# A change to a kernel

A Trainium2 kernel in raw Bass. Each change is traced through the code before it is run; then its result is given, and at the end why.

## The inputs

From the reference program:

~~~python
kernel_name = 'mk_seq_postln_d1_jaxref_r4_10acc4'
_drawn_inputs = setup_inputs
def setup_inputs(seed: int=0):
    np.random.seed(seed)
    _w = jnp.asarray
    def _L0_attn_setup():
        import jax, jax.numpy as jnp
        import numpy as np
        D_MODEL = 256
        D_STATE = 16
        D_CONV = 4
        EXPAND = 2
        D_INNER = EXPAND * D_MODEL
        DT_RANK = D_MODEL // 16
        BATCH = 4
        SEQ = 512
        key = jax.random.key(seed)
        ks = jax.random.split(key, 9)
        s = lambda k, shape, sc: jax.random.normal(k, shape, jnp.float32) * sc
        x = s(ks[0], (BATCH, SEQ, D_MODEL), 1.0)
        W_in = s(ks[1], (2 * D_INNER, D_MODEL), D_MODEL ** (-0.5))
        conv_w = s(ks[2], (D_INNER, D_CONV), D_CONV ** (-0.5))
        conv_b = s(ks[3], (D_INNER,), 0.02)
        W_xproj = s(ks[4], (DT_RANK + 2 * D_STATE, D_INNER), D_INNER ** (-0.5))
        W_dt = s(ks[5], (D_INNER, DT_RANK), DT_RANK ** (-0.5))
        b_dt = jax.random.uniform(ks[6], (D_INNER,), jnp.float32, -4.0, -1.0)
        A_log = jnp.log(jnp.tile(jnp.arange(1, D_STATE + 1, dtype=jnp.float32), (D_INNER, 1)))
        D_skip = jnp.ones((D_INNER,), jnp.float32)
        W_out = s(ks[7], (D_MODEL, D_INNER), D_INNER ** (-0.5))
        return dict(x=x, W_in=W_in, conv_w=conv_w, conv_b=conv_b, W_xproj=W_xproj, W_dt=W_dt, b_dt=b_dt, A_log=A_log, D_skip=D_skip, W_out=W_out)
    _L0_attn_in = _L0_attn_setup()
    def _L0_ffn_setup():
        import jax, jax.numpy as jnp
        import numpy as np
        DIM = 256
        HIDDEN = 768
        SCALE = 1.0 / 127.0
        def _dequant(w_int, dtype):
            return w_int.astype(dtype) * jnp.asarray(SCALE, dtype)
        key = jax.random.key(seed)
        k_x, k_g, k_u, k_d = jax.random.split(key, 4)
        x = jax.random.normal(k_x, (4, 512, DIM), dtype=jnp.float32)
        w_gate = jax.random.randint(k_g, (HIDDEN, DIM), -127, 128, dtype=jnp.int32)
        w_up = jax.random.randint(k_u, (HIDDEN, DIM), -127, 128, dtype=jnp.int32)
        w_down = jax.random.randint(k_d, (DIM, HIDDEN), -127, 128, dtype=jnp.int32)
        return {'x': x, 'w_gate': w_gate, 'w_up': w_up, 'w_down': w_down}
    _L0_ffn_in = _L0_ffn_setup()
    _d = {'L0_attn_x': _L0_attn_in['x'], 'L0_attn_W_in': _L0_attn_in['W_in'], 'L0_attn_conv_w': _L0_attn_in['conv_w'], 'L0_attn_conv_b': _L0_attn_in['conv_b'], 'L0_attn_W_xproj': _L0_attn_in['W_xproj'], 'L0_attn_W_dt': _L0_attn_in['W_dt'], 'L0_attn_b_dt': _L0_attn_in['b_dt'], 'L0_attn_A_log': _L0_attn_in['A_log'], 'L0_attn_D_skip': _L0_attn_in['D_skip'], 'L0_attn_W_out': _L0_attn_in['W_out'], 'L0_ffn_w_gate': _L0_ffn_in['w_gate'], 'L0_ffn_w_up': _L0_ffn_in['w_up'], 'L0_ffn_w_down': _L0_ffn_in['w_down']}
    _x0 = _d['L0_attn_x']
    _d['L0_attn_x'] = jax.random.normal(jax.random.fold_in(jax.random.key(seed), 1), (8, 1024, 256), dtype=_x0.dtype)
    del _x0
    return _d
def setup_inputs(seed=0):
    import zlib
    import numpy as np
    out = dict(_drawn_inputs(seed))
    spreads = {'L0_attn_D_skip': (1.0, 0.2)}
    factors = {'L0_attn_conv_b': 4.852}
    for name, (base, spread) in spreads.items():
        noise = np.random.default_rng([zlib.crc32(name.encode()), seed]).standard_normal(out[name].shape)
        drawn = base * np.exp(spread * noise) if base else spread * noise
        out[name] = jnp.asarray(drawn.astype(out[name].dtype))
    for name, factor in factors.items():
        out[name] = (out[name] * factor).astype(out[name].dtype)
    return out
~~~

## The kernel

This version passes the check below. Parts that the changes do not touch are left out, as marked.

~~~python
from contextlib import ExitStack
import concourse.bass as bass
from concourse import mybir
P = 128
T = 512
TB = T // P
TS = 32
DM = 256
DI = 512
CB = DI // P
N = 16
R = 16
KW = 4
HD = 768
HB = HD // P
DH = DM // P
EPS = 1e-5
QUADS = CB * N // 4
STEPS = CB * N
EXP_LN_SET = "natural_log_exp_and_others"
ALU = mybir.AluOpType
ACT = mybir.ActivationFunctionType
# ... lines 23 to 49 stand in the diff
    ("side", 0), ("decay", 0), ("hT", 0), ("decay", 1), ("hT", 1), ("side", 1), ("decay", 2), ("side", 2),
    ("decay", 3), ("side", 3),
    ("u", 0), ("u", 1), ("hT", 2), ("u", 2), ("u", 3), ("hT", 3), ("sz", 0), ("sz", 1), ("hT", 4),
    ("sz", 2), ("sz", 3), ("decay", 4), ("side", 4), ("decay", 5), ("hT", 5), ("side", 5),
    ("decay", 6), ("hT", 6), ("side", 6), ("decay", 7), ("hT", 7), ("side", 7),
# ... lines 55 to 73 stand in the diff
    def __add__(self, d):
        return Chunk(self.row, self.half + d)
    @property
    def parity(self):
        return self.half % 2
    def count(self, per, i):
        return self.row * (2 * per) + (self.half * per + i)
    def tokens(self):
        return self.row * (2 * T) + self.half * T
def wait(eng, sem, value):
    if not isinstance(value, int) or value > 0:
        eng.wait_ge(sem, value)
# ... lines 86 to 92 left out
def mamba_ffn(nc, x, xT, W_inT, conv_w, conv_b, W_xT, W_dtT, b_dt, A_log, D_skip, W_outT,
              w_gT, w_uT, w_dT, out):
    ROWS = x.shape[0] // (2 * T)
    bc_dram = nc.dram_tensor("bc_scratch", [2 * N, T], F32, kind="Internal").ap()
    with ExitStack() as ctx:
        def sb(name, shape, dt=F32):
            return ctx.enter_context(nc.sbuf_tensor(name, shape, dt))
        def pb(name):
            return ctx.enter_context(nc.psum_tensor(name, [P, 512], F32))
        def sem(name):
            return ctx.enter_context(nc.semaphore(name))
        w_in = sb("w_in", [P, DH, 2 * DI])
        w_x = sb("w_x", [P, CB, R + 2 * N])
        w_dt = sb("w_dt", [R, DI])
        w_out = sb("w_out", [P, CB, DM])
        w_g = sb("w_g", [P, DH, HD])
        w_u = sb("w_u", [P, DH, HD])
        w_d = sb("w_d", [P, HB, DM])
        cw = sb("cw", [P, CB, KW])
        cbias = sb("cbias", [P, CB])
        bdt = sb("bdt", [P, CB])
# ... lines 114 to 120 stand in the diff
        spare = sb("spare", [P, 1])
        xt = sb("xt", [P, 2, DH, T])
        res = sb("res", [P, TB, DM])
        xi = sb("xi", [P, 2, KW - 1 + T])
        hist = sb("hist", [P, CB, KW - 1])
        acc = sb("acc", [P, CB, T])
# ... lines 127 to 133 stand in the diff
        dbl = sb("dbl", [R + 2 * N, T])
        drive = sb("drive", [P, 4, 2, T])
# ... lines 136 to 142 stand in the diff
        var = sb("var", [P, 2, TB])
        rstd = sb("rstd", [P, 2, TB])
        decay = [pb(f"decay{i}") for i in range(3)]
        tp = [pb(f"tp{i}") for i in range(2)]
        yb = pb("yb")
        bx = pb("bx")
        by = pb("by")
        l_in = sem("l_in"); l_cv = sem("l_cv"); l_w = sem("l_w"); l_xt = [sem("l_xt0"), sem("l_xt1")]; l_res = sem("l_res")
# ... lines 151 to 167 stand in the diff
            (cbias[:, :], conv_b),
        ]
        loads = [
# ... lines 171 to 174 left out
            (dsk[:, :], D_skip),
            (w_out[:, :, :], W_outT.rearrange("(a p) n -> p a n", p=P)),
            (w_g[:, :, :].bitcast(I32), w_gT.rearrange("(a p) n -> p a n", p=P)),
            (w_u[:, :, :].bitcast(I32), w_uT.rearrange("(a p) n -> p a n", p=P)),
# ... lines 179 to 185 stand in the diff
            def load_xt(k):
                eng.dma_start(xt[:, k.parity, :, :],
                              xT[:, bass.ds(k.tokens(), T)].rearrange("(a p) t -> p a t", p=P))\
                   .then_inc(l_xt[k.parity], 16)
# ... lines 190 to 213 left out
            def chunk(k, tail, head, more, late=True):
# ... lines 215 to 220 left out
                if more:
                    if tail:
                        wait(eng, p_up, k.count(6, 0))
                    else:
                        wait(eng, p_z, k.count(4, 4))
                    load_xt(k + 2)
                if head:
                    for g in range(4):
                        wait(eng, g_dr, k.count(32, 24 + 2 * g + 2))
# ... lines 230 to 248 left out
            kl = Chunk(ROWS - 1, 1)
# ... lines 250 to 252 left out
            eng.wait_ge(st_out, 2 * ROWS * 16)
        @block.gpsimd
        def _(eng):
            def drive_unit(k, j):
                cb, n = j // 8, 2 * (j % 8)
                wait(eng, v_h, k.count(STEPS, 2 * (j - 4) + 2))
# ... lines 259 to 262 left out
                src = dtu[:, cb, :].rearrange("p (o t) -> p o t", o=1).to_broadcast([P, 2, T])
                nc.gpsimd.tensor_tensor(drive[:, j % 4, :, :], src, b_all[:, n:n + 2, :],
                                        ALU.mult).then_inc(g_dr, 1)
            def diagonals(k, g):
                if g == 0:
                    wait(eng, l_c, k.count(16 * N, 16 * N))
                wait(eng, p_y, k.count(64, -64 + 4 * (12 + g) + 4))
# ... lines 270 to 275 stand in the diff
                  .then_inc(g_n[norm], 1)
                eng.wait_ge(g_n[norm], k.count(2, 1))
                nc.gpsimd.tensor_tensor(rstd[:, norm, :], var[:, norm, :], half_neg[:, :], ALU.pow)\
                  .then_inc(g_n[norm], 1)
            def chunk(k, tail, head, late=True, first=False):
                for q in range(QUADS):
                    drive_unit(k, 2 * q)
                    drive_unit(k, 2 * q + 1)
# ... lines 284 to 292 stand in the diff
                    if q in (14, 15) and head:
                        diagonals(k + 1, q - 14)
            nc.gpsimd.memset(ident[:, :], 0.0).then_inc(g_set, 1)
            nc.gpsimd.memset(half_neg[:, :], -0.5).then_inc(g_set, 1)
            nc.gpsimd.memset(eps[:, :], EPS).then_inc(g_set, 1)
            nc.gpsimd.memset(of_token[:, :], 1.0).then_inc(g_set, 1)
            eng.wait_ge(g_set, 4)
            nc.gpsimd.affine_select(out=ident[:, :], in_=ident[:, :], compare_op=ALU.not_equal, fill=1.0,
                                    base=0, pattern=[[-1, P]], channel_multiplier=1).then_inc(g_set, 1)
            eng.wait_ge(g_set, 5)
            for base, sign in ((0, 1), (3, -1)):
                nc.gpsimd.affine_select(out=of_token[:, :], in_=of_token[:, :], compare_op=ALU.is_ge,
                                        fill=0.0, base=base, pattern=[[-4 * sign, TS]],
                                        channel_multiplier=sign).then_inc(g_set, 1)
                eng.wait_ge(g_set, 6 if sign > 0 else 7)
            for half in range(2):
                chunk(Chunk(0, half), half == 1, True, False, half == 0)
            with eng.Fori(1, ROWS - 1) as row:
                for half in range(2):
                    chunk(Chunk(row, half), True, True)
# ... lines 313 to 318 stand in the diff
        def _(eng):
            act = nc.scalar.activation
            def decay_step(k, i):
                cb, n = i // N, i % N
                wait(eng, v_h, k.count(STEPS, decay_before(k.parity, i) + 1))
# ... lines 324 to 327 left out
            def evacuate(k, g):
                wait(eng, p_t, k.count(64, g + 1))
                wait(eng, p_y, k.count(64, g - 3))
                act(hT[:, g % 4, :], tp[g % 2][:, :], ACT.Copy).then_inc(a_ev, 1)
            def copy_xi(k, cb, bank=bx):
                wait(eng, p_xi, k.count(4, cb + 1))
                if cb >= 2:
                    wait(eng, v_conv, k.count(24, 6 * (cb - 1)))
# ... lines 336 to 352 stand in the diff
                for b in range(2):
                    act(dbl[:, b * T // 2:(b + 1) * T // 2], bx[b * P // 2:b * P // 2 + R + 2 * N, 0:T // 2],
                        ACT.Copy).then_inc(a_dbl, 1)
            def softplus_log(k, half):
                tmp = xi[:, :, 0:T]
                wait(eng, v_mn, k.count(2, half + 1))
# ... lines 359 to 374 stand in the diff
                    if what == "z":
                        copy_z(k, i)
                    if what == "xproj" and head:
                        copy_dbl(k + 1)
                    if what == "log" and head:
# ... lines 380 to 387 stand in the diff
                        tanh_gate(k + -1, i)
            def decays(k, q, j, head):
# ... lines 390 to 392 left out
                elif head:
# ... lines 394 to 399 left out
            def silu_quads(k, q, tail, head):
                for step in SILU_ORDER:
                    what, i = step
                    if what == "decay":
                        decays(k, q + i // 4, i % 4, head)
# ... lines 405 to 411 stand in the diff
                        silu_z(k, i)
            def chunk(k, tail, head, first=False):
                q = 0
                while q < QUADS:
                    if q == SILU_QUAD:
                        silu_quads(k, q, tail, head)
                        q += 2
                        continue
# ... lines 420 to 426 stand in the diff
                copy_xi(k0, cb, (bx, by)[cb % 2])
            for cb in range(CB):
# ... lines 429 to 432 left out
            act(a_neg[:, :, :], a_neg[:, :, :], ACT.Exp).then_inc(a_set, 1)
            softplus_log(k0, 0)
            eng.wait_ge(v_set, SETUP_V)
# ... lines 436 to 438 left out
            for half in range(2):
                chunk(Chunk(0, half), half == 1, True, half == 0)
            with eng.Fori(1, ROWS - 1) as row:
                for half in range(2):
                    chunk(Chunk(row, half), True, True)
            for half in range(2):
                chunk(Chunk(ROWS - 1, half), True, half == 0)
# ... lines 446 to 453 stand in the diff
                tanh_gate(kl, m)
        @block.vector
        def _(eng):
            tt, ts, stt = nc.vector.tensor_tensor, nc.vector.tensor_scalar, nc.vector.scalar_tensor_tensor
            def scan(k, i):
                q = i // 4
                wait(eng, a_da, k.count(STEPS, i + 1))
                if i % 2 == 0:
                    wait(eng, g_dr, k.count(32, i // 2 + 1))
# ... lines 463 to 465 left out
                if k.parity:
                    start = state[:, i:i + 1]
                    if i == 0:
                        eng.wait_ge(v_st, k.count(QUADS // 2, QUADS // 2))
                elif i % 4 == 0 and q >= 2:
                    eng.wait_ge(v_st, k.count(QUADS // 2, q - 1))
                nc.vector.tensor_tensor_scan(h[:, q % 2, :, i % 4], decay[decay_bank(k.parity, i)][:, :],
                                             drive[:, (i // 2) % 4, i % 2, :], start, ALU.mult, ALU.add)\
                  .then_inc(v_h, 1)
# ... lines 475 to 488 stand in the diff
                if part == 0:
                    wait(eng, v_conv, k.count(24, done))
                    wait(eng, v_dtu, k.count(2, 0))
                    if k.parity:
                        nc.vector.tensor_copy(xi[:, s, 0:KW - 1], hist[:, cb, :]).then_inc(v_conv, 1)
                    else:
                        nc.vector.memset(xi[:, s, 0:KW - 1], 0.0).then_inc(v_conv, 1)
                    wait(eng, a_xi, k.count(4, cb + 1))
                    wait(eng, a_u, k.count(4, 0))
                    eng.wait_ge(v_conv, k.count(24, done + 1))
                    nc.vector.tensor_copy(hist[:, cb, :], xi[:, s, T:T + KW - 1])\
                      .then_inc(v_conv, 1)
                    ts(acc[:, cb, :], xi[:, s, 3:3 + T], cw[:, cb, 3:4], cbias[:, cb:cb + 1],
                       ALU.mult, ALU.add).then_inc(v_conv, 1)
# ... lines 503 to 505 left out
                for tap in taps:
                    eng.wait_ge(v_conv, k.count(24, done + 5 - tap))
                    stt(acc[:, cb, :], xi[:, s, tap:tap + T], cw[:, cb, tap:tap + 1], acc[:, cb, :],
                        ALU.mult, ALU.add).then_inc(v_conv, 1)
            def add_bias(k, cb, bank=bx):
                wait(eng, p_dt, k.count(4, cb + 1))
                if cb == 0:
                    wait(eng, a_u, k.count(4, 4))
                ts(acc[:, cb, :], bank[:, :], bdt[:, cb:cb + 1], None, ALU.add).then_inc(v_xb, 1)
            def clamp(k, half):
# ... lines 516 to 518 left out
                else:
                    eng.wait_ge(v_conv, k.count(24, 24))
                ts(xi[:, :, 0:T], acc[:, 2 * half:2 * half + 2, :], 40.0, None, ALU.min).then_inc(v_mn, 1)
            def dt_half(k, half):
# ... lines 523 to 525 left out
                tt(dt[:, two, :], acc[:, two, :], xi[:, :, 0:T], ALU.max).then_inc(v_dt, 1)
                eng.wait_ge(v_dt, k.count(2, half + 1))
                wait(eng, a_u, k.count(4, 4))
                wait(eng, g_dr, k.count(32, -32 + 16 * (half + 1)))
                tt(dtu[:, two, :], dt[:, two, :], u[:, k.parity, two, :], ALU.mult).then_inc(v_dtu, 1)
            def add_and_stats(k, tb, norm, ready, bank, done, stat):
                wait(eng, ready, k.count(4, tb + 1))
                if norm == 0 and tb == 0:
                    wait(eng, l_res, k.count(16, 16))
                tt(res[:, tb, :], bank[:, 0:DM], res[:, tb, :], ALU.add).then_inc(done, 1)
                eng.wait_ge(done, k.count(4, tb + 1))
                nc.vector.bn_stats(stats[:, norm, tb, :], res[:, tb, :]).then_inc(stat, 1)
                eng.wait_ge(stat, k.count(8, 2 * tb + 1))
                nc.vector.memset(spare[:, :], 0.0)
                nc.vector.bn_aggr(mv[:, norm, tb, :], stats[:, norm, tb, :]).then_inc(stat, 1)
            def normalise(k, norm, done):
                wait(eng, g_n[norm], k.count(2, 2))
                for tb in range(TB):
                    ts(res[:, tb, :], res[:, tb, :], mv[:, norm, tb, 0:1], rstd[:, norm, tb:tb + 1],
                       ALU.subtract, ALU.mult).then_inc(done, 1)
            def gate_silu(k, m):
                wait(eng, a_th, k.count(6, m + 1))
                stt(hid[:, m, :], hid[:, m, :], 1.0, bx[:, :], ALU.add, ALU.mult).then_inc(v_gs, 1)
            def hidden(k, m):
                wait(eng, p_up, k.count(6, m + 1))
                eng.wait_ge(v_gs, k.count(6, m + 1))
                tt(hid[:, m, :], by[:, :], hid[:, m, :], ALU.mult).then_inc(v_hid, 1)
            def side(k, q, j, tail, head, first, late):
                for what, i, *part in DVE_SIDE.get((q, j), []):
                    if what == "dt_half":
                        if i == 1:
                            dt_half(k, 1)
                        elif head:
# ... lines 559 to 569 stand in the diff
                        clamp(k + 1, i)
                    if what == "r1" and tail:
                        add_and_stats(k + -1, i, 0, p_out, by, v_r1, v_s1)
                    if what == "norm1" and tail:
                        normalise(k + -1, 0, v_x1)
                    if what == "gs" and tail:
                        gate_silu(k + -1, i)
# ... lines 577 to 583 stand in the diff
                for q in range(QUADS):
                    for j in range(4):
                        scan(k, 4 * q + j)
                        side(k, q, j, tail, head, first, late)
                    if not k.parity:
# ... lines 589 to 591 left out
            for cb in range(CB):
                conv(k0, cb, 0)
                conv(k0, cb, 1)
            eng.wait_ge(l_w, ALL_LOADED)
            for w, s in ((w_g, 1.0 / 127.0), (w_u, 1.0 / 127.0)):
# ... lines 597 to 605 stand in the diff
                add_bias(k0, cb, (bx, by)[cb % 2])
            clamp(k0, 0)
            dt_half(k0, 0)
            clamp(k0, 1)
            for half in range(2):
                chunk(Chunk(0, half), half == 1, True, half == 0, False)
            with eng.Fori(1, ROWS - 1) as row:
                for half in range(2):
                    chunk(Chunk(row, half), True, True)
            for half in range(2):
# ... lines 616 to 622 stand in the diff
            for m in range(HB):
# ... lines 624 to 630 stand in the diff
            mm = nc.tensor.matmul
            def transposes(k, g):
                q, f = g // 4, g % 4
                if f == 0:
                    wait(eng, v_h, k.count(STEPS, 4 * q + 4))
                wait(eng, a_ev, k.count(64, g - 1))
                for b in range(4):
                    t0 = (4 * f + b) * TS
# ... lines 639 to 660 stand in the diff
                for i, (lhsT, rhs) in enumerate(pairs):
                    last = mm(bank, lhsT, rhs, start=i == 0, stop=i == len(pairs) - 1)
                last.then_inc(done, 1)
            def in_xi(k, cb, tail_before, banks=(bx,)):
                if cb < len(banks):
                    wait(eng, l_xt[k.parity], k.row * 16 + (k.half // 2 + 1) * 16)
                    if tail_before:
                        wait(eng, v_r2, k.count(4, -8))
                    else:
                        wait(eng, v_xb, k.count(4, 0))
                else:
# ... lines 672 to 685 stand in the diff
                wait(eng, a_xi, k.count(4, 4))
                wait(eng, a_u, k.count(4, 4))
                for c in range(CB):
                    for b in range(2):
                        last = mm(bx[b * P // 2:b * P // 2 + R + 2 * N, 0:T // 2], w_x[:, c, :],
                                  u[:, k.parity, c, b * T // 2:(b + 1) * T // 2],
                                  start=c == 0, stop=c == CB - 1)
                last.then_inc(p_x, 1)
            def dt_proj(k, cb, banks=(bx,)):
                if cb < len(banks):
                    wait(eng, a_dbl, k.count(2, 2))
# ... lines 697 to 718 stand in the diff
                    wait(eng, v_x1, k.count(4, 4))
                else:
                    wait(eng, a_x1T, k.count(2, 1))
                for tb in range(TB):
                    last = nc.tensor.transpose(by[:, tb * P:(tb + 1) * P],
                                               res[:, tb, dh * P:(dh + 1) * P], ident[:, :])
                last.then_inc(p_x1T, 1)
            def gate_up(k, m, weight, bank, done):
                x1 = xt[:, (k.parity + 1) % 2, :, :]
                product(bank[:, :], [(weight[:, d, m * P:(m + 1) * P], x1[:, d, :])
                                     for d in range(DH)], done)
            def gate(k, m, before):
                if m == 0:
                    wait(eng, a_x1T, k.count(2, 2))
                    wait(eng, *before)
# ... lines 734 to 764 stand in the diff
                        turn_x1(k + -1, i)
# ... lines 766 to 774 stand in the diff
                        g = 4 * (q - 1) + j
                        if g >= 0:
# ... lines 777 to 783 stand in the diff
                            sum_states(k + -1, 63 + g)
            eng.wait_ge(l_in, 16)
            k0 = Chunk(0, 0)
            for cb in range(CB):
                in_xi(k0, cb, False, (bx, by))
# ... lines 789 to 792 left out
            eng.wait_ge(g_set, 5)
            eng.wait_ge(v_set, SETUP_V)
            for half in range(2):
                chunk(Chunk(0, half), half == 1, True, half == 0, half == 1)
            with eng.Fori(1, ROWS - 1) as row:
                for half in range(2):
                    chunk(Chunk(row, half), True, True)
            for half in range(2):
                chunk(Chunk(ROWS - 1, half), True, half == 0)
            kl = Chunk(ROWS - 1, 1)
            for g in range(60, 64):
# ... lines 804 to 820 stand in the diff
    import numpy as np
    import concourse.bacc as bacc
    from concourse.bass_utils import run_bass_kernel_spmd
    def columns(v):
        return np.asarray(v).reshape(-1, P).T
    x = np.ascontiguousarray(L0_attn_x).reshape(-1, DM)
# ... lines 827 to 840 left out
~~~

## The check

Each version is built for the chip and then run in the instruction-level simulator with its race detector on. The run must end, and the outputs must be finite and agree with the reference within bounds. A version can fail by a data race, a semaphore race, a deadlock, NaN or inf, wrong values, a read of memory that it has not written, or a refusal by the build. The simulator fills memory that was never written with NaN and refuses most reads of bytes that still belong to an earlier tile.

## Change 1, to the kernel above

~~~diff
--- before.py
+++ after.py
@@ -23,27 +23,26 @@
 F32 = mybir.dt.float32
 I32 = mybir.dt.int32
 PE_SIDE = {
-    (0, 0): [("xi", 0)], (0, 1): [("gT", 0)], (0, 2): [("xi", 1)], (0, 3): [("gT", 1)],
-    (1, 0): [("xi", 2)], (1, 1): [("gT", 2)], (1, 2): [("xi", 3)], (1, 3): [("gT", 3)],
-    (2, 0): [("z", 0)], (2, 1): [("out", 0)], (2, 3): [("z", 1)],
-    (3, 0): [("out", 1)], (3, 1): [("z", 2)], (3, 3): [("z", 3)],
-    (4, 0): [("out", 2)], (4, 2): [("out", 3)], (5, 1): [("xproj", 0)],
+    (0, 0): [("xi", 0)], (0, 2): [("xi", 1)], (1, 0): [("xi", 2)], (1, 2): [("xi", 3)],
+    (1, 3): [("turn", 3)], (2, 0): [("z", 0)], (2, 2): [("z", 1)],
+    (2, 3): [("out", 0)], (3, 1): [("z", 2)], (3, 3): [("out", 1)], (4, 0): [("z", 3)],
+    (4, 2): [("out", 2)], (5, 0): [("out", 3)], (5, 1): [("xproj", 0)],
     (5, 3): [("x1T", 0)], (6, 0): [("dt", 0)], (6, 1): [("dt", 1), ("x1T", 1)],
-    (6, 2): [("dt", 2)], (6, 3): [("dt", 3)],
+    (6, 2): [("dt", 2)], (6, 3): [("dt", 3), ("turn", 0)],
     (7, 1): [("gate", 0)], (7, 3): [("up", 0)], (8, 1): [("gate", 1)], (8, 3): [("up", 1)],
-    (9, 1): [("gate", 2)], (9, 3): [("up", 2)], (10, 1): [("gate", 3)], (10, 3): [("up", 3)],
+    (9, 1): [("gate", 2)], (9, 3): [("up", 2)], (10, 0): [("turn", 1)], (10, 1): [("gate", 3)],
+    (10, 3): [("up", 3)],
     (11, 1): [("gate", 4)], (11, 3): [("up", 4)], (12, 1): [("gate", 5)], (12, 3): [("up", 5)],
-    (13, 2): [("down", 0)], (14, 0): [("down", 1)], (14, 2): [("down", 2)], (15, 1): [("down", 3)],
+    (13, 2): [("down", 0)], (13, 3): [("turn", 2)], (14, 1): [("down", 1)], (14, 3): [("down", 2)],
+    (15, 1): [("down", 3)],
 }
 ACT_SIDE = {
-    (0, 1): [("xi", 0)], (0, 2): [("gT", 0)], (0, 3): [("xi", 1)],
-    (1, 0): [("gT", 1)], (1, 1): [("xi", 2)], (1, 2): [("gT", 2)], (1, 3): [("xi", 3)],
-    (2, 0): [("gT", 3)], (2, 1): [("z", 0)], (3, 0): [("z", 1)], (3, 2): [("z", 2)],
-    (4, 0): [("z", 3)],
+    (0, 1): [("xi", 0)], (0, 3): [("xi", 1)], (1, 0): [("y", 3)], (1, 1): [("xi", 2)], (1, 3): [("xi", 3)],
+    (2, 1): [("z", 0)], (2, 3): [("z", 1)], (3, 2): [("z", 2)], (4, 1): [("z", 3)], (5, 0): [("y", 0)],
     (5, 2): [("xproj", 0)], (6, 0): [("x1T", 0)], (6, 2): [("x1T", 1)],
-    (7, 2): [("tanh", 0)], (8, 2): [("tanh", 1)], (9, 2): [("tanh", 2)], (10, 2): [("tanh", 3)],
-    (11, 2): [("tanh", 4)], (12, 2): [("tanh", 5)],
-    (13, 0): [("log", 0)], (14, 2): [("log", 1)],
+    (7, 2): [("tanh", 0)], (8, 2): [("tanh", 1)], (9, 0): [("y", 1)], (9, 2): [("tanh", 2)],
+    (10, 2): [("tanh", 3)], (11, 2): [("tanh", 4)], (12, 2): [("tanh", 5)],
+    (13, 0): [("y", 2), ("log", 0)], (14, 2): [("log", 1)],
 }
 SILU_QUAD = 4
 SILU_ORDER = [
@@ -55,19 +54,20 @@
 ]
 DVE_SIDE = {
     (0, 0): [("dt_half", 1)], (0, 2): [("conv", 0, 0)], (0, 3): [("conv", 0, 1)],
-    (1, 0): [("conv", 1, 0), ("gate_y", 3)],
-    (1, 1): [("conv", 1, 1)],
-    (1, 2): [("norm2", 0), ("conv", 2, 0)], (1, 3): [("conv", 2, 1)],
-    (2, 0): [("conv", 3, 0)], (2, 1): [("conv", 3, 1)], (2, 3): [("r1", 0)],
-    (3, 1): [("r1", 1)], (4, 1): [("r1", 2)], (4, 3): [("r1", 3)], (5, 0): [("norm1", 0)],
-    (5, 1): [("gate_y", 0)], (6, 1): [("xb", 0)], (6, 2): [("xb", 1)],
-    (6, 3): [("xb", 2)], (7, 0): [("xb", 3)], (7, 1): [("min", 0)],
-    (7, 3): [("gs", 0)], (8, 1): [("hid", 0)], (8, 3): [("gs", 1)], (9, 1): [("gate_y", 1), ("hid", 1)],
-    (9, 3): [("gs", 2)], (10, 1): [("hid", 2)], (10, 3): [("gs", 3)], (11, 1): [("hid", 3)],
-    (11, 3): [("gs", 4)], (12, 1): [("hid", 4)], (12, 3): [("gs", 5)], (13, 1): [("hid", 5), ("gate_y", 2)],
+    (1, 0): [("conv", 1, 0)], (1, 1): [("conv", 1, 1)],
+    (1, 2): [("norm2", 0), ("conv", 2, 0)], (1, 3): [("conv", 2, 1)], (2, 0): [("skip", 3), ("conv", 3, 0)],
+    (2, 1): [("conv", 3, 1)], (3, 0): [("r1", 0)],
+    (4, 0): [("r1", 1)], (4, 3): [("r1", 2)], (5, 1): [("r1", 3)], (5, 2): [("norm1", 0)],
+    (6, 1): [("xb", 0)], (6, 2): [("xb", 1)],
+    (6, 3): [("xb", 2)], (7, 0): [("xb", 3)], (7, 1): [("skip", 0), ("min", 0)],
+    (7, 3): [("gs", 0)], (8, 1): [("hid", 0)], (8, 3): [("gs", 1)], (9, 1): [("hid", 1)],
+    (9, 3): [("gs", 2)], (10, 1): [("hid", 2)], (10, 2): [("skip", 1)], (10, 3): [("gs", 3)],
+    (11, 1): [("hid", 3)],
+    (11, 3): [("gs", 4)], (12, 1): [("hid", 4)], (12, 3): [("gs", 5)], (13, 1): [("hid", 5)],
     (13, 3): [("dt_half", 0), ("min", 1)],
-    (14, 0): [("r2", 0)], (14, 2): [("r2", 1)], (15, 0): [("r2", 2)], (15, 2): [("r2", 3)],
+    (14, 0): [("skip", 2), ("r2", 0)], (14, 3): [("r2", 1)], (15, 1): [("r2", 2)], (15, 3): [("r2", 3)],
 }
+POOL_GATE = {2: 3, 8: 0, 11: 1, 15: 2}
 class Chunk:
     def __init__(self, row, half):
         self.row, self.half = row, half
@@ -114,7 +114,6 @@
         dsk = sb("dsk", [P, CB])
         a_neg = sb("a_neg", [P, CB, N])
         ident = sb("ident", [P, P])
-        diag_d = sb("diag_d", [P, CB, P])
         of_token = sb("of_token", [P, TS])
         half_neg = sb("half_neg", [P, TB])
         eps = sb("eps", [P, TB])
@@ -127,7 +126,7 @@
         u = sb("u", [P, 2, CB, T])
         dt = sb("dt", [P, CB, T])
         dtu = sb("dtu", [P, CB, T])
-        sz = sb("sz", [P, TB, DI])
+        sz = sb("sz", [P, CB, T])
         b_all = sb("b_all", [P, N, T])
         c_col = sb("c_col", [P, 4, N])
         diag_c = sb("diag_c", [P, 4, N, TS])
@@ -136,7 +135,8 @@
         h = sb("h", [P, 2, T, 4])
         state = sb("state", [P, STEPS])
         hT = sb("hT", [P, 4, T])
-        yg = sb("yg", [P, TB, DI])
+        yt = sb("yt", [P, T])
+        yg = sb("yg", [P, CB, T])
         hid = sb("hid", [P, HB, T])
         stats = sb("stats", [P, 2, TB, 6])
         mv = sb("mv", [P, 2, TB, 2])
@@ -151,17 +151,17 @@
         st_bc = sem("st_bc"); l_c = sem("l_c"); l_b = [sem(f"l_b{g}") for g in range(4)]
         st_out = sem("st_out")
         p_t = sem("p_t"); p_y = sem("p_y"); p_xi = sem("p_xi"); p_z = sem("p_z"); p_x = sem("p_x")
-        p_dt = sem("p_dt"); p_gT = sem("p_gT"); p_out = sem("p_out"); p_x1T = sem("p_x1T")
+        p_dt = sem("p_dt"); p_turn = sem("p_turn"); p_out = sem("p_out"); p_x1T = sem("p_x1T")
         p_gate = sem("p_gate"); p_up = sem("p_up"); p_down = sem("p_down")
         a_da = sem("a_da"); a_ev = sem("a_ev"); a_xi = sem("a_xi"); a_u = sem("a_u"); a_z = sem("a_z")
         a_sz = sem("a_sz"); a_dbl = sem("a_dbl"); a_e = sem("a_e"); a_ln = sem("a_ln")
-        a_gT = sem("a_gT"); a_x1T = sem("a_x1T"); a_th = sem("a_th"); a_set = sem("a_set")
-        v_h = sem("v_h"); v_st = sem("v_st"); v_yg = sem("v_yg"); v_conv = sem("v_conv")
+        a_y = sem("a_y"); a_x1T = sem("a_x1T"); a_th = sem("a_th"); a_set = sem("a_set")
+        v_h = sem("v_h"); v_st = sem("v_st"); v_y = sem("v_y"); v_conv = sem("v_conv")
         v_xb = sem("v_xb"); v_mn = sem("v_mn"); v_dt = sem("v_dt"); v_dtu = sem("v_dtu")
         v_r1 = sem("v_r1"); v_s1 = sem("v_s1"); v_x1 = sem("v_x1"); v_gs = sem("v_gs")
         v_hid = sem("v_hid"); v_r2 = sem("v_r2"); v_s2 = sem("v_s2"); v_o = sem("v_o")
         v_set = sem("v_set")
-        g_set = sem("g_set"); g_dr = sem("g_dr"); g_dc = sem("g_dc")
+        g_set = sem("g_set"); g_dr = sem("g_dr"); g_dc = sem("g_dc"); g_y = sem("g_y")
         g_n = [sem("g_n1"), sem("g_n2")]
         conv_loads = [
             (cw[:, :, :], conv_w.rearrange("(a p) n -> p a n", p=P)),
@@ -179,7 +179,7 @@
             (w_d[:, :, :].bitcast(I32), w_dT.rearrange("(a p) n -> p a n", p=P)),
         ]
         ALL_LOADED = 16 * (1 + len(loads))
-        SETUP_V = 8
+        SETUP_V = 4
         block = ctx.enter_context(nc.Block())
         @block.sync
         def _(eng):
@@ -270,6 +270,10 @@
                 mask = of_token[:, :].rearrange("p (o t) -> p o t", o=1).to_broadcast([P, N, TS])
                 col = c_col[:, g, :].rearrange("p (b o) -> p b o", o=1).to_broadcast([P, N, TS])
                 nc.gpsimd.tensor_tensor(diag_c[:, g, :, :], mask, col, ALU.mult).then_inc(g_dc, 1)
+            def gate_y(k, cb):
+                wait(eng, v_y, k.count(4, cb + 1))
+                wait(eng, a_sz, k.count(4, cb + 1))
+                nc.gpsimd.tensor_tensor(yg[:, cb, :], yg[:, cb, :], sz[:, cb, :], ALU.mult).then_inc(g_y, 1)
             def inverse_std(k, norm):
                 wait(eng, (v_s1, v_s2)[norm], k.count(8, 8))
                 nc.gpsimd.tensor_tensor(var[:, norm, :], mv[:, norm, :, 1], eps[:, :], ALU.add)\
@@ -284,9 +288,15 @@
                     if q == 0 and first:
                         diagonals(k, 0)
                         diagonals(k, 1)
+                    if q in POOL_GATE:
+                        cb = POOL_GATE[q]
+                        if cb < CB - 1:
+                            gate_y(k, cb)
+                        elif not first:
+                            gate_y(k + -1, cb)
                     if q == 1 and late:
                         inverse_std(k + -2, 1)
-                    if q == 4 and tail:
+                    if q == 5 and tail:
                         inverse_std(k + -1, 0)
                     if q in (0, 1):
                         diagonals(k, q + 2)
@@ -313,6 +323,7 @@
             for half in range(2):
                 chunk(Chunk(ROWS - 1, half), True, half == 0)
             inverse_std(Chunk(ROWS - 1, 0), 1)
+            gate_y(Chunk(ROWS - 1, 1), CB - 1)
             inverse_std(Chunk(ROWS - 1, 1), 0)
             inverse_std(Chunk(ROWS - 1, 1), 1)
         @block.scalar
@@ -336,17 +347,21 @@
                 else:
                     wait(eng, v_dt, k.count(2, 0))
                 act(xi[:, cb % 2, KW - 1:], bank[:, :], ACT.Copy).then_inc(a_xi, 1)
-            def copy_z(k, tb):
-                wait(eng, p_z, k.count(4, tb + 1))
-                wait(eng, v_yg, k.count(4, 0))
-                act(sz[:, tb, :], bx[:, :], ACT.Copy).then_inc(a_z, 1)
+            def copy_z(k, cb):
+                wait(eng, p_z, k.count(4, cb + 1))
+                wait(eng, g_y, k.count(4, cb - 3))
+                act(sz[:, cb, :], bx[:, :], ACT.Copy).then_inc(a_z, 1)
+            def copy_y(k, cb):
+                wait(eng, p_y, k.count(64, 16 * (cb + 1)))
+                wait(eng, p_turn, k.count(4, cb))
+                act(yt[:, :], yb[:, :], ACT.Copy).then_inc(a_y, 1)
             def silu_u(k, cb):
                 wait(eng, v_conv, k.count(24, 6 * (cb + 1)))
-                wait(eng, p_y, k.count(64, -64))
+                wait(eng, v_y, k.count(4, -4))
                 act(u[:, k.parity, cb, :], acc[:, cb, :], ACT.Silu).then_inc(a_u, 1)
-            def silu_z(k, tb):
-                eng.wait_ge(a_z, k.count(4, tb + 1))
-                act(sz[:, tb, :], sz[:, tb, :], ACT.Silu).then_inc(a_sz, 1)
+            def silu_z(k, cb):
+                eng.wait_ge(a_z, k.count(4, cb + 1))
+                act(sz[:, cb, :], sz[:, cb, :], ACT.Silu).then_inc(a_sz, 1)
             def copy_dbl(k):
                 wait(eng, p_x, k.count(1, 1))
                 wait(eng, st_bc, k.count(16, 0))
@@ -359,16 +374,13 @@
                 act(tmp, tmp, ACT.Exp).then_inc(a_e, 1)
                 eng.wait_ge(a_e, k.count(2, half + 1))
                 act(tmp, tmp, ACT.Ln, bias=1.0).then_inc(a_ln, 1)
-            def copy_gT(k, cb):
-                wait(eng, p_gT, k.count(4, cb + 1))
-                act(hid[:, cb, :], by[:, :], ACT.Copy).then_inc(a_gT, 1)
             def copy_x1T(k, dh):
                 wait(eng, p_x1T, k.count(2, dh + 1))
                 act(xt[:, (k.parity + 1) % 2, dh, :], by[:, :], ACT.Copy).then_inc(a_x1T, 1)
             def tanh_gate(k, m):
                 wait(eng, p_gate, k.count(6, m + 1))
                 act(hid[:, m, :], bx[:, :], ACT.Tanh, scale=0.5).then_inc(a_th, 1)
-            def side(k, q, j, tail, head):
+            def side(k, q, j, tail, head, first):
                 for what, i in ACT_SIDE.get((q, j), []):
                     if what == "xi" and head:
                         copy_xi(k + 1, i)
@@ -380,8 +392,11 @@
                         if i == 0:
                             nc.scalar.preload_act_table_set(EXP_LN_SET)
                         softplus_log(k + 1, i)
-                    if what == "gT" and tail:
-                        copy_gT(k + -1, i)
+                    if what == "y":
+                        if i < CB - 1:
+                            copy_y(k, i)
+                        elif not first:
+                            copy_y(k + -1, i)
                     if what == "x1T" and tail:
                         copy_x1T(k + -1, i)
                     if what == "tanh" and tail:
@@ -405,7 +420,7 @@
                     if what == "hT":
                         evacuations(k, q + i // 4, i % 4, False)
                     if what == "side":
-                        side(k, q + i // 4, i % 4, tail, head)
+                        side(k, q + i // 4, i % 4, tail, head, False)
                     if what == "u" and head:
                         silu_u(k + 1, i)
                     if what == "sz":
@@ -420,7 +435,7 @@
                     for j in range(4):
                         decays(k, q, j, head)
                         evacuations(k, q, j, first)
-                        side(k, q, j, tail, head)
+                        side(k, q, j, tail, head, first)
                     q += 1
             k0 = Chunk(0, 0)
             for cb in range(CB):
@@ -446,8 +461,7 @@
             kl = Chunk(ROWS - 1, 1)
             for g in range(60, 64):
                 evacuate(kl, g)
-            for cb in range(CB):
-                copy_gT(kl, cb)
+            copy_y(kl, CB - 1)
             for dh in range(DH):
                 copy_x1T(kl, dh)
             for m in range(HB):
@@ -475,14 +489,13 @@
             def save_state(k, q):
                 eng.wait_ge(v_h, k.count(STEPS, 4 * q + 4))
                 nc.vector.tensor_copy(state[:, 4 * q:4 * q + 4], h[:, q % 2, T - 1, :]).then_inc(v_st, 1)
-            def gate_y(k, cb):
-                wait(eng, p_y, k.count(64, 16 * (cb + 1)))
+            def add_skip(k, cb):
+                wait(eng, p_turn, k.count(4, cb + 1))
                 if cb == 0:
-                    wait(eng, a_sz, k.count(4, 4))
-                    wait(eng, p_gT, k.count(4, 0))
-                cols = slice(cb * P, (cb + 1) * P)
-                tt(yg[:, :, cols], yb[:, :].rearrange("p (a c) -> p a c", c=P), sz[:, :, cols], ALU.mult)\
-                    .then_inc(v_yg, 1)
+                    wait(eng, p_out, k.count(4, 0))
+                    wait(eng, a_u, k.count(4, 4))
+                stt(yg[:, cb, :], u[:, k.parity, cb, :], dsk[:, cb:cb + 1], by[:, :], ALU.mult, ALU.add)\
+                    .then_inc(v_y, 1)
             def conv(k, cb, part):
                 s = cb % 2
                 done = 6 * cb
@@ -559,11 +572,11 @@
                             dt_half(k + 1, 0)
                     if what == "conv" and head:
                         conv(k + 1, i, part[0])
-                    if what == "gate_y":
-                        if i < 3:
-                            gate_y(k, i)
+                    if what == "skip":
+                        if i < CB - 1:
+                            add_skip(k, i)
                         elif not first:
-                            gate_y(k + -1, 3)
+                            add_skip(k + -1, i)
                     if what == "xb" and head:
                         add_bias(k + 1, i)
                     if what == "min" and head:
@@ -577,7 +590,7 @@
                     if what == "hid" and tail:
                         hidden(k + -1, i)
                     if what == "r2" and tail:
-                        add_and_stats(k + -1, i, 1, p_down, (by, bx)[i % 2], v_r2, v_s2)
+                        add_and_stats(k + -1, i, 1, p_down, (bx, by)[i % 2], v_r2, v_s2)
                     if what == "norm2" and late:
                         normalise(k + -2, 1, v_o)
             def chunk(k, tail, head, first=False, late=True):
@@ -597,9 +610,6 @@
                 ts(w[:, :, :], w[:, :, :].bitcast(I32), s, None, ALU.mult).then_inc(v_set, 1)
             ts(w_d[:, :, :], w_d[:, :, :].bitcast(I32), 1.0 / 127.0, 0.5, ALU.mult, ALU.mult)\
                 .then_inc(v_set, 1)
-            eng.wait_ge(g_set, 5)
-            for cb in range(CB):
-                ts(diag_d[:, cb, :], ident[:, :], dsk[:, cb:cb + 1], None, ALU.mult).then_inc(v_set, 1)
             eng.wait_ge(a_set, 1)
             ts(a_neg[:, :, :], a_neg[:, :, :], -1.0, None, ALU.mult).then_inc(v_set, 1)
             for cb in range(CB):
@@ -616,7 +626,7 @@
                 chunk(Chunk(ROWS - 1, half), True, half == 0)
             kl = Chunk(ROWS - 1, 1)
             normalise(kl + -1, 1, v_o)
-            gate_y(kl, 3)
+            add_skip(kl, CB - 1)
             for tb in range(TB):
                 add_and_stats(kl, tb, 0, p_out, by, v_r1, v_s1)
             normalise(kl, 0, v_x1)
@@ -624,7 +634,7 @@
                 gate_silu(kl, m)
                 hidden(kl, m)
             for tb in range(TB):
-                add_and_stats(kl, tb, 1, p_down, (by, bx)[tb % 2], v_r2, v_s2)
+                add_and_stats(kl, tb, 1, p_down, (bx, by)[tb % 2], v_r2, v_s2)
             normalise(kl, 1, v_o)
         @block.tensor
         def _(eng):
@@ -639,22 +649,16 @@
                     last = nc.tensor.transpose(tp[g % 2][:, b * P:(b + 1) * P],
                                                h[:, q % 2, t0:t0 + TS, :].rearrange("p t s -> p (t s)"), ident[:, :])
                 last.then_inc(p_t, 1)
-            def skip_term(k, cb):
-                wait(eng, v_yg, k.count(4, cb))
-                wait(eng, a_u, k.count(4, 4))
-                for tb in range(TB):
-                    mm(yb[:, tb * P:(tb + 1) * P], u[:, k.parity, cb, tb * P:(tb + 1) * P],
-                       diag_d[:, cb, :], start=tb == 0, stop=False, skip_group_check=True)
             def sum_states(k, g):
                 q, f = g // 4, g % 4
                 if g % 16 == 0:
-                    skip_term(k, g // 16)
+                    wait(eng, a_y, k.count(4, g // 16))
                 if g < 16 and f == 0:
                     wait(eng, g_dc, k.count(4, q + 1))
                 wait(eng, a_ev, k.count(64, g + 1))
                 for b in range(4):
                     last = mm(yb[b * TS:(b + 1) * TS, f * P:(f + 1) * P], diag_c[:, q % 4, 4 * f + b, :],
-                              hT[:, g % 4, b * P:(b + 1) * P], start=False, stop=q % 4 == 3,
+                              hT[:, g % 4, b * P:(b + 1) * P], start=g % 16 == 0, stop=q % 4 == 3,
                               skip_group_check=True)
                 last.then_inc(p_y, 1)
             def product(bank, pairs, done):
@@ -672,14 +676,14 @@
                     wait(eng, a_xi, k.count(4, cb - len(banks) + 1))
                 product(banks[cb % len(banks)][:, :], [(w_in[:, d, cb * P:(cb + 1) * P], xt[:, k.parity, d, :])
                                    for d in range(DH)], p_xi)
-            def in_z(k, tb, head):
-                if tb == 0 and head:
+            def in_z(k, cb, head):
+                if cb == 0 and head:
                     wait(eng, a_xi, k.count(4, 8))
-                if tb == 0 and not head:
+                if cb == 0 and not head:
                     wait(eng, v_r2, k.count(4, -4))
-                if tb > 0:
-                    wait(eng, a_z, k.count(4, tb))
-                product(bx[:, :], [(xt[:, k.parity, d, tb * P:(tb + 1) * P], w_in[:, d, DI:2 * DI])
+                if cb > 0:
+                    wait(eng, a_z, k.count(4, cb))
+                product(bx[:, :], [(w_in[:, d, DI + cb * P:DI + (cb + 1) * P], xt[:, k.parity, d, :])
                                    for d in range(DH)], p_z)
             def x_proj(k, z_before):
                 wait(eng, a_z, z_before)
@@ -697,22 +701,19 @@
                 else:
                     wait(eng, v_xb, k.count(4, cb - len(banks) + 1))
                 product(banks[cb % len(banks)][:, :], [(w_dt[:, cb * P:(cb + 1) * P], dbl[0:R, :])], p_dt)
-            def turn_gated(k, cb):
-                wait(eng, v_yg, k.count(4, cb + 1))
-                if cb == 0:
-                    wait(eng, v_r2, k.count(4, -1))
-                else:
-                    wait(eng, a_gT, k.count(4, cb))
+            def turn_y(k, cb, before):
+                wait(eng, a_y, k.count(4, cb + 1))
+                wait(eng, *before)
                 for tb in range(TB):
                     last = nc.tensor.transpose(by[:, tb * P:(tb + 1) * P],
-                                               yg[:, tb, cb * P:(cb + 1) * P], ident[:, :])
-                last.then_inc(p_gT, 1)
+                                               yt[:, tb * P:(tb + 1) * P], ident[:, :])
+                last.then_inc(p_turn, 1)
             def out_proj(k, tb):
                 if tb == 0:
-                    wait(eng, a_gT, k.count(4, 4))
+                    wait(eng, g_y, k.count(4, 4))
                 else:
                     wait(eng, v_r1, k.count(4, tb))
-                product(by[:, 0:DM], [(hid[:, c, tb * P:(tb + 1) * P], w_out[:, c, :])
+                product(by[:, 0:DM], [(yg[:, c, tb * P:(tb + 1) * P], w_out[:, c, :])
                                       for c in range(CB)], p_out)
             def turn_x1(k, dh):
                 if dh == 0:
@@ -734,31 +735,45 @@
                 else:
                     wait(eng, v_gs, k.count(6, m))
                 gate_up(k, m, w_g, bx, p_gate)
-            def up(k, m):
-                if m == 0:
+            def up(k, m, next_chunk):
+                if next_chunk and m % 3 == 0:
+                    wait(eng, v_y, (k + 1).count(4, m // 3 + 1))
+                elif m == 0:
                     wait(eng, a_x1T, k.count(2, 2))
                 else:
                     wait(eng, v_hid, k.count(6, m))
                 gate_up(k, m, w_u, by, p_up)
-            def down(k, tb):
+            def down(k, tb, next_chunk):
                 if tb < 2:
                     wait(eng, v_hid, k.count(6, 6))
                 else:
                     wait(eng, v_r2, k.count(4, tb - 1))
-                product((by, bx)[tb % 2][:, 0:DM], [(hid[:, m, tb * P:(tb + 1) * P], w_d[:, m, :])
+                if tb == 1 and next_chunk:
+                    wait(eng, v_y, (k + 1).count(4, 3))
+                product((bx, by)[tb % 2][:, 0:DM], [(hid[:, m, tb * P:(tb + 1) * P], w_d[:, m, :])
                                                     for m in range(HB)], p_down)
-            def side(k, q, j, tail, head, tail_before):
+            def turn(k, cb, tail, first, second):
+                if cb == CB - 1:
+                    if not first:
+                        turn_y(k + -1, cb, (v_y, (k + -1).count(4, cb)) if second else (v_r2, k.count(4, -4)))
+                elif not tail:
+                    turn_y(k, cb, (v_y, k.count(4, cb)))
+                elif cb == 0:
+                    turn_y(k, cb, (a_x1T, (k + -1).count(2, 2)))
+                else:
+                    turn_y(k, cb, (v_hid, (k + -1).count(6, 3 * cb)))
+            def side(k, q, j, tail, head, first, second):
                 for what, i in PE_SIDE.get((q, j), []):
                     if what == "xi" and head:
-                        in_xi(k + 1, i, tail_before)
+                        in_xi(k + 1, i, not (first or second))
                     if what == "z":
                         in_z(k, i, head)
                     if what == "xproj" and head:
                         x_proj(k + 1, k.count(4, 4))
                     if what == "dt" and head:
                         dt_proj(k + 1, i)
-                    if what == "gT" and tail:
-                        turn_gated(k + -1, i)
+                    if what == "turn":
+                        turn(k, i, tail, first, second)
                     if what == "out" and tail:
                         out_proj(k + -1, i)
                     if what == "x1T" and tail:
@@ -766,9 +781,9 @@
                     if what == "gate" and tail:
                         gate(k + -1, i, (v_xb, (k + 1).count(4, 4)) if head else (a_z, k.count(4, 4)))
                     if what == "up" and tail:
-                        up(k + -1, i)
+                        up(k + -1, i, True)
                     if what == "down" and tail:
-                        down(k + -1, i)
+                        down(k + -1, i, True)
             def chunk(k, tail, head, first=False, second=False):
                 for q in range(QUADS):
                     for j in range(4):
@@ -777,7 +792,7 @@
                             transposes(k, g)
                         elif not first:
                             transposes(k + -1, 64 + g)
-                        side(k, q, j, tail, head, not (first or second))
+                        side(k, q, j, tail, head, first, second)
                         if g >= 1:
                             sum_states(k, g - 1)
                         elif not first:
@@ -804,17 +819,16 @@
                 transposes(kl, g)
                 sum_states(kl, g - 1)
             sum_states(kl, 63)
-            for cb in range(CB):
-                turn_gated(kl, cb)
+            turn_y(kl, CB - 1, (v_r2, kl.count(4, 0)))
             for tb in range(TB):
                 out_proj(kl, tb)
             for dh in range(DH):
                 turn_x1(kl, dh)
             for m in range(HB):
                 gate(kl, m, (v_r2, kl.count(4, 0)))
-                up(kl, m)
+                up(kl, m, False)
             for tb in range(TB):
-                down(kl, tb)
+                down(kl, tb, False)
 def kernel(L0_attn_x, L0_attn_W_in, L0_attn_conv_w, L0_attn_conv_b, L0_attn_W_xproj, L0_attn_W_dt,
            L0_attn_b_dt, L0_attn_A_log, L0_attn_D_skip, L0_attn_W_out, L0_ffn_w_gate, L0_ffn_w_up,
            L0_ffn_w_down):
~~~

### Trace

1. Hunks in order.
- Schedules: PE, ACT and DVE tables move; "gT"/"gate_y" become "turn", "y", "skip"; POOL_GATE is new.
- Buffers: `diag_d` goes, `yt` [P,T] arrives; `sz`, `yg` become [P,CB,T].
- Semaphores: p_gT, a_gT, v_yg become p_turn, a_y, v_y; g_y added; SETUP_V 8 to 4.
- Pool: `gate_y` (yg, sz); first `inverse_std` moves to q 5.
- ACT: `copy_z` waits g_y, `copy_y` reads yb, `silu_u` waits v_y.
- DVE: `add_skip` reads by and u; r2 banks swap to (bx, by); diag_d setup goes.
- PE: `skip_term` goes, `start=g % 16 == 0`; in_z transposed; `turn_y`, `out_proj`, `up`, `down` get new waits; epilogues follow.

2. Space and constants. diag_d was 4*128*4 = 2048 bytes per partition and yt is 512*4 = 2048; sz and yg stay 8192. v_set now gets w_g, w_u, w_d and a_neg: 4, as SETUP_V says. The removed `eng.wait_ge(g_set, 5)` on DVE guarded ident; DVE reads ident no more and PE keeps its own wait. dsk is behind `eng.wait_ge(l_w, ALL_LOADED)` on DVE.

3. PSUM bits in yb. At g=0 (f=0) four matmuls with start write partitions 0-31, 32-63, 64-95, 96-127, columns 0-127. Does the second start wipe the first's bits? The Trainium skill's PSUM page measures the cleared region as the bank times the 32-partition quadrants written, so each clears only its own quadrant. Then g=1..3 meet clear bits and overwrite columns 128-511; g=4 adds to f=0. Stale sums of the previous cb are therefore replaced. The unchanged x_proj also interleaves two groups in different quadrants of one bank.

4. Layout. Token is (4f+b)*32+t, so yb holds token-in-block on partitions and (f, channel) on columns. `turn_y` transposes each 128-block, giving by[channel, tb*128+token], which matches u[:, parity, cb, :]. in_z with w_in columns DI+cb*P as lhsT gives [channel, token] for sz. `out_proj` takes yg[:, c, tokens] as lhsT. All agree.

5. Operand legality. `stt(yg, u, dsk, by)` has one PSUM tensor input and a [P,1] scalar; legal. Pool's gate touches SBUF only.

6. yb and yt hand-over. copy_y(k,cb) waits p_y 16(cb+1) and p_turn 4k+cb; sum_states at g=16cb waits a_y 4k+cb; turn_y waits a_y 4k+cb+1. So yb is not overwritten before its copy, nor yt before its turn. Slots: y0 at ACT (5,0) needs sum 15, which PE does at (5,0); PE (5,1) then needs a_y. y3 of k-1 at ACT (1,0) needs sum 63, PE (1,0); sum_states(k,0) comes at PE (1,1). No loop here, unless evacuations differ oddly; their helper's lines are left out.

7. Bank by through a steady chunk k, in PE order.
- turn 3 of k-1 (1,3): v_r2 4(k-1), all r2 of k-2 read.
- out 0 (2,3): g_y 4k, which follows add_skip(k-1,3) reading by.
- out 1..3: v_r1. x1T 0: v_x1. x1T 1: a_x1T.
- turn 0 (6,3): a_x1T 2k. up 0: v_y 4k+1. up 1, 2: v_hid.
- turn 1 (10,0): v_hid 6(k-1)+3. up 3: v_y 4k+2. up 4, 5: v_hid.
- turn 2 (13,3): v_hid 6k. down 1: v_y 4k+3. down 3: v_r2 of tb 1.
Every writer waits for the last reader. Bank bx: down 0 waits v_hid 6, which follows gs; down 2 waits v_r2 1; the next in_xi waits v_r2 (k+1).count(4,-8), all that is due from k-2 at chunk k.

8. Startup for by. Chunk 0 turn 0 waits v_y 0 only, while add_bias(k0) read by. PE has already waited v_xb 4 in in_xi(k1,0), through `wait(eng, v_xb, k.count(4, 0))`. Turns 1, 2 wait v_y 1, 2. Chunk 1 turn 3 takes the `second` arm, v_y 3. Chunk 2 needs v_r2 4, which chunk 1 supplies.

9. u, yg, sz. silu_u(k+1) overwrites chunk k-1's parity and waits v_y 4k, all four skips of k-1; skip 3 is at DVE (2,0), before the SiLU quads. add_skip(k,0) waits p_out 4k, so yg is free, cb 1..3 following on the same queue behind that wait. copy_z(k,cb) waits g_y 4k+cb-3, exactly gate_y(k-1,cb). gate_y waits a_sz and v_y at cb+1. hid: tanh waits p_gate, raised by PE after the earlier down; the skill's tensor page says matmuls finish in program order.

10. Cycles. The tightest is PE (10,0): turn 1 needs hid 2 at DVE (10,1). That needs scans 40, 41 and p_up 3 from PE (9,3); scan 40 reuses h[0], whose q=8 transposes sit at PE (9,*). ACT's (10,0) evacuation needs transposes(36), issued before the side work. It closes; skip 1 at DVE (10,2) follows, then up 3.
Path of out 0: y3 ACT (1,0), turn PE (1,3), skip 3 DVE (2,0), Pool gate q 2 after its drive units, PE (2,3), r1 0 DVE (3,0). Scan 12 needs Pool q 3, behind a gate that only needs DVE (2,0).
PE out 3 at (5,0) needs r1 2 at DVE (4,3); r1 2 needs out 2 at PE (4,2). r1 3 (5,1) precedes Pool q 5 `inverse_std`, whose drive units 10 and 11 come first, so norm1 at (5,2) is fed. x1T follows at PE (5,3).
Turn 2 at PE (13,3) needs hid 5 (13,1) and y2 (13,0); skip 2 precedes r2 0 at DVE (14,0); down 1 and down 2 follow at (14,1), (14,3). Pool gates q 8, 11, 15 wait for DVE (7,1), (10,2), (14,0), none of which needs later drives.

11. Flags and epilogue. Pool's first argument is half==0 in chunk 0, so no gate for chunk -1; the ACT call inside silu_quads passes False but meets only y 0. Epilogue: copy_y, then turn_y(kl,3), which also waits v_r2 of kl-1, then add_skip, Pool gate_y(kl,3), out_proj on g_y follow in an order no queue inverts; up with False uses a_x1T and v_hid, down with False v_hid and v_r2. Each new semaphore has one incrementing engine.

12. Nothing found stands. The riskiest new access is PE rewriting by between FFN uses while DVE's add_skip reads it; `wait(eng, v_y, (k + 1).count(4, m // 3 + 1))` and its partner in `down` close it. The forecast is a pass, with residual doubt over the left-out evacuation and decay lines.

Verdict before the run: it passes the check (chance of passing: 86 in 100).

### Result

The version passed the check.

## Why change 1 passed

A near version deadlocked:

~~~text
DeadlockException: Deadlock detected!
simulate(): machine quiescent with 49 timeline(s) still parked — deadlock:
  core 0 I-121: parked on SemWait { wait: SyncWait { sync_type: semaphore, id: 131, ant_name: Some("a_dbl"), wait_mode: sem_ge_imm, wait_value: Some(6), wait_reg: None }, receive_overhead_ns: 0 }
  core 0 I-1670: parked on SemWait { wait: SyncWait { sync_type: semaphore, id: 138, ant_name: Some("v_h"), wait_mode: sem_ge_imm, wait_value: Some(85), wait_reg: None }, receive_overhead_ns: 8 }
[cut]
~~~

From that version to this one:

~~~diff
--- before.py
+++ after.py
@@ -297,5 +297,5 @@
                     if q == 1 and late:
                         inverse_std(k + -2, 1)
-                    if q == 4 and tail:
+                    if q == 5 and tail:
                         inverse_std(k + -1, 0)
                     if q in (0, 1):
~~~

The place that could most easily break is Pool's `inverse_std(k + -1, 0)`. It waits for `(v_s1, v_s2)[norm]` at `k.count(8, 8)`, so for r1 3, which change 1 moves from DVE (4, 3) to `(5, 1): [("r1", 3)]`. DVE reaches that only after scans 20 and 21. Scan 20 waits `g_dr` at `i // 2 + 1` = 11 within its chunk, so for drive unit 10. Pool issues `drive_unit(k, 2 * q)` first, so units 10 and 11 precede the wait under `if q == 5 and tail:`.

Under `if q == 4 and tail:` Pool had issued only units 0 to 9. It waits for r1 3, while DVE waits at scan 20 for unit 10: a cycle.

The near run fits. I-1670 waits v_h for 85 = 64 + 21, the end of scan 20 in chunk 1, the first chunk with a tail. I-121's `a_dbl` 6 = 2·2 + 2 is chunk 2's dbl, which ACT copies later in chunk 1, at (5, 2). The printed part names neither Pool nor DVE; that these two close the cycle follows from the code. In the kernel before the change, q 4 was safe: r1 3 at (4, 3) follows scan 19, which needs unit 9, issued in q 4. The order in which each engine issues its instructions, and the waits among them, come from the code.

The trace in hindsight. The forecast was right. Step 10 decided it: "r1 3 (5,1) precedes Pool q 5 `inverse_std`, whose drive units 10 and 11 come first". Recounted, scans 20 and 21 need unit 10 and scan 22 needs unit 11, both issued in q 5 before the wait. The step did not test q 4.

Recounted and holding: a_x1T 2k, v_hid 6(k-1)+3 and v_y 4k+2 in step 7; v_y 3 and v_r2 4 in step 8; g_y 4k+cb-3 in step 9.

Step 6 closes its evacuation path subject to left-out lines, and step 12 carries that doubt; the pass settles it for the simulator. Step 3's PSUM bits rest on the skill's PSUM page; not run on a chip.

To carry over. When a change delays a statistic in one engine's schedule, recount what the engine waiting for it must issue first. Here Pool's wait has to come after every drive unit that the scans ahead of r1 3 consume.
